# A change to a kernel

A Trainium2 kernel in Tile for eight cores. Each change is traced through the code before it is run; then its result is given, and at the end why.

## The inputs

From the reference program:

~~~python
kernel_name = 'mk_flamingo_gated_d2_seqx_r8_3b3645'
~~~

The reference program's inputs, by name, type and shape, before any split over the cores:

~~~text
x: bfloat16 [16, 100, 128]
ctx_1024: bfloat16 [16, 1444, 128]
g_xattn: bfloat16 [2]
g_ffn: bfloat16 [2]
L0_xattn_ln_m_w: bfloat16 [128]
L0_xattn_ln_m_b: bfloat16 [128]
L0_xattn_ln_l_w: bfloat16 [128]
L0_xattn_ln_l_b: bfloat16 [128]
L0_xattn_Wq: bfloat16 [128, 512]
L0_xattn_Wkv: bfloat16 [128, 1024]
L0_xattn_Wout: bfloat16 [512, 128]
L0_ffn_weight: bfloat16 [128, 128]
L0_ffn_aux_weight1: bfloat16 [128, 128]
L0_ffn_aux_weight2: bfloat16 [128, 128]
L0_ffn_bias: bfloat16 [128]
L1_xattn_Wq: bfloat16 [1024, 128]
L1_xattn_Wk: bfloat16 [1024, 128]
L1_xattn_Wv: bfloat16 [1024, 128]
L1_xattn_Wo: bfloat16 [128, 1024]
L1_xattn_bo: bfloat16 [128]
L1_ffn_W_in: bfloat16 [128, 128]
L1_ffn_in_norm_w: bfloat16 [128]
L1_ffn_Wr: bfloat16 [8, 128]
L1_ffn_expert_bias: bfloat16 [8]
L1_ffn_Wg: bfloat16 [8, 512, 128]
L1_ffn_Wu: bfloat16 [8, 512, 128]
L1_ffn_Wd: bfloat16 [8, 128, 512]
L1_ffn_enorm_w: bfloat16 [8, 128]
L1_ffn_out_norm_w: bfloat16 [128]
L1_ffn_W_out: bfloat16 [128, 128]
~~~

## The kernel

This version passes the check below.

~~~python
from contextlib import ExitStack
from concourse import mybir
F32 = mybir.dt.float32
BF = mybir.dt.bfloat16
AF = mybir.ActivationFunctionType
ALU = mybir.AluOpType
AX = mybir.AxisListType
NB = 2
NT = 100
D = 128
NK = 1444
MAIN = 1408
TAIL = NK - MAIN
NE = 8
FF = 512
EPS = 1e-5
REPS = 1.1920928955078125e-07
R128 = 128 ** 0.5
CORES = ("core_a", "core_b", "hbm")
def input_shard_spec():
    return {"x": (CORES, None, None), "ctx_1024": (CORES, None, None)}
def kernel(tc, ins, outs):
    nc = tc.nc
    with (
        tc.sbuf_pool(name="const", bufs=1) as cp,
        tc.sbuf_pool(name="work", bufs=2) as wk,
        tc.sbuf_pool(name="probs", bufs=6) as pp,
        tc.psum_pool(name="ps_m", bufs=2) as ps_m,
        nc.allow_low_precision(reason="bf16 matmul operands"),
    ):
        Kernel(tc, ins, outs[0], cp, wk, pp, ps_m).run()
class Fillers:
    def __init__(self):
        self.q = []
    def add(self, *gens):
        self.q.extend(gens)
    def advance(self, n):
        while n > 0 and self.q:
            try:
                next(self.q[0])
                n -= 1
            except StopIteration:
                self.q.pop(0)
    def drain(self):
        self.advance(10**9)
def mix(*gens):
    gens = list(gens)
    while gens:
        for g in list(gens):
            try:
                next(g)
                yield
            except StopIteration:
                gens.remove(g)
class Kernel:
    def __init__(self, tc, ins, out, cp, wk, pp, ps_m):
        self.tc, self.nc, self.ins, self.out = tc, tc.nc, ins, out
        self.cp, self.wk, self.pp = cp, wk, pp
        self.ps_m = ps_m
        self.fill = Fillers()
        self.safe = False
        self.qw1, self.x2T = {}, {}
    def m(self, shape, name, dtype=F32):
        return self.ps_m.tile(shape, dtype, tag="m", name=name)
    def s2(self, name):
        return self.ps_s.tile([128, 2, 512], F32, tag="s", name=name)
    def raw_col(self, name, eng):
        raw = self.cp.tile([128, 1], BF, name=name + "_raw")
        eng.dma_start(out=raw[:], in_=self.ins[name].rearrange("(d o) -> d o", o=1))
        return raw
    def row(self, name, n, eng):
        t = self.cp.tile([128, n], BF, name=name + "_r")
        src = self.ins[name]
        src = src[:, :].flatten() if len(src.shape) > 1 else src[:]
        eng.dma_start(out=t[:], in_=src.partition_broadcast(128))
        return t
    def cvt(self, r, name):
        t = self.cp.tile([128, 1], F32, name=name)
        self.nc.gpsimd.tensor_copy(out=t[:], in_=r[:])
        return t
    def load_ctx(self, b, eng, a, c):
        ctx = self.ins["ctx_1024"]
        if a < 11:
            eng.dma_start(
                out=self.ctx[b][:, a:c, :], in_=ctx[b, 0:MAIN, :].rearrange("(p j) d -> p j d", j=11)[:, a:c, :]
            )
        else:
            eng.dma_start(out=self.ctx[b][0:TAIL, 11, :], in_=ctx[b, MAIN:NK, :])
    def load_w1(self, n, eng):
        t = self.cp.tile([128, 8, D], BF, name="w1" + n)
        eng.dma_start(out=t[:], in_=self.ins["L1_xattn_" + n].rearrange("(k p) d -> p k d", p=128))
        self.w1[n] = t
    def startup(self):
        from concourse.masks import make_identity
        nc, cp, ins = self.nc, self.cp, self.ins
        sp, act, dve = nc.sync, nc.scalar, nc.vector
        names = {"wl": "L0_xattn_ln_l_w", "bl": "L0_xattn_ln_l_b", "wm": "L0_xattn_ln_m_w", "bm": "L0_xattn_ln_m_b"}
        self.idf = cp.tile([128, 128], F32, name="idf")
        make_identity(nc, self.idf[:])
        self.mhalf = cp.tile([128, 16], F32, name="mhalf")
        dve.memset(self.mhalf[:], -0.5)
        self.ctx = [cp.tile([128, 12, D], BF, name=f"ctx{b}") for b in range(NB)]
        self.ctxT = [cp.tile([128, 12, D], BF, name=f"ctxT{b}") for b in range(NB)]
        for b in range(NB):
            dve.memset(self.ctx[b][:, 11, :], 0.0)
        self.qTm = cp.tile([128, NB, 2, 4, NT], BF, name="qTm")
        for i in range(2):
            nc.gpsimd.memset(self.qTm[64 - 64 * i : 128 - 64 * i, :, i, :, :], 0.0)
        self.x100 = cp.tile([NT, NB, D], BF, name="x100")
        sp.dma_start(out=self.x100[:], in_=ins["x"].rearrange("b t d -> t b d"))
        self.load_ctx(0, act, 0, 4)
        raw = {"wm": self.raw_col(names["wm"], act)}
        self.wkv0 = cp.tile([128, 1024], BF, name="wkv0")
        sp.dma_start(out=self.wkv0[:], in_=ins["L0_xattn_Wkv"][:, :])
        self.wq0 = cp.tile([128, 512], BF, name="wq0")
        sp.dma_start(out=self.wq0[:], in_=ins["L0_xattn_Wq"][:, :])
        raw["wl"] = self.raw_col(names["wl"], sp)
        raw["bl"] = self.raw_col(names["bl"], sp)
        self.load_ctx(0, sp, 4, 11)
        self.load_ctx(0, sp, 11, 12)
        self.wm_r = self.row(names["wm"], D, sp)
        self.bm_r = self.row(names["bm"], D, sp)
        raw["bm"] = self.raw_col(names["bm"], sp)
        self.load_ctx(1, sp, 0, 11)
        self.load_ctx(1, sp, 11, 12)
        self.wl_r = self.row(names["wl"], D, sp)
        self.bl_r = self.row(names["bl"], D, sp)
        self.gx = self.row("g_xattn", 2, sp)
        self.gf = self.row("g_ffn", 2, sp)
        self.w1 = {}
        warm = cp.tile([128, 1], F32, name="warm")
        act.activation(out=warm[:], in_=self.mhalf[:, 0:1], func=AF.Exp)
        self.mvl = cp.tile([NT, NB, 2], F32, name="mv_lat")
        self.r2 = cp.tile([NT, NB], F32, name="r2")
        self.z = cp.tile([NT, NB, D], BF, name="zlat")
        self.lq = cp.tile([128, NB, NT], BF, name="lq")
        self.lk = cp.tile([128, NB, NT], BF, name="lk")
        self.kT = cp.tile([128, NB, 4, NT], BF, name="kT")
        self.qw = cp.tile([128, NB, 8, NT], BF, name="qw")
        self.lat = cp.tile([NT, NB, D], BF, name="lat")
        self.last_qw = {}
        self.idb = cp.tile([128, 128], BF, name="idb")
        self.ctx_alloc(0)
        self.ctx_alloc(1)
        st = cp.tile([NT, 6], F32, name="st_x0")
        dve.bn_stats(out=st[:], in_=self.x100[:, 0, :])
        dve.tensor_copy(out=self.idb[:], in_=self.idf[:])
        dve.bn_aggr(out=self.mvl[:, 0, :], in_=st[:])
        self.bn(0, 0)
        self.rsqrt(self.r2[:, 0:1], self.mvl[:, 0, 1:2], EPS * EPS, scale=1.0 + EPS)
        self.ctx_transpose(0, 0, act.copy)
        self.bn(0, 1)
        self.bn(0, 2)
        self.wm_c, self.wl_c, self.bl_c = (self.cvt(raw[k], k + "_c") for k in ("wm", "wl", "bl"))
        self.lat_z(0)
        wc = cp.tile([128, 128], BF, name="wc")
        dve.tensor_scalar(out=wc[:], in0=self.idf[:], scalar1=-1.0 / 128, scalar2=self.wm_c[:], op0=ALU.add, op1=ALU.mult)
        self.cw = cp.tile([128, 128], BF, name="cw")
        q = self.lat_q(0)
        next(q)
        self.bn(0, 3)
        pow0 = self.aggr(0, 0)
        self.wkT = cp.tile([128, 4, D], BF, name="wkT")
        t = self.m([128, 4, D], "wkT_ps")
        for k in range(4):
            nc.tensor.matmul(t[:, k, :], lhsT=self.wkv0[:, k * 128 : (k + 1) * 128], rhs=wc[:], start=True, stop=True)
        act.copy(out=self.wkT[:], in_=t[:])
        next(q)
        self.ctx_transpose(0, 4, act.copy)
        dve.scalar_tensor_tensor(out=self.cw[:], in0=self.idf[:], scalar=-1.0 / 128, in1=self.wm_r[:], op0=ALU.add, op1=ALU.mult)
        for j in range(4, 6):
            self.bn(0, j)
        for _ in q:
            pass
        self.qw_mm = self.last_mm
        self.bm_c = self.cvt(raw["bm"], "bm_c")
        self.bd = cp.tile([128, 1], F32, name="bd")
        nc.gpsimd.tensor_tensor(out=self.bd[:], in0=self.bl_c[:], in1=self.bm_c[:], op=ALU.subtract)
        self.bm_raw = raw["bm"]
        self.ctx_values(0, 0)
        for j in range(6, 8):
            self.bn(0, j)
        pow4 = self.aggr(0, 4)
        self.ctx_transpose(0, 8, act.copy)
        self.gates = [i.ins for i in (pow4, self.qw_mm, self.last_qw[0], self.last_qw[1])]
    def late_loads(self):
        nc, cp, ins = self.nc, self.cp, self.ins
        sp = nc.sync
        self.load_w1("Wq", sp)
        self.load_w1("Wk", sp)
        self.wout0 = cp.tile([128, 4, D], BF, name="wout0")
        sp.dma_start(out=self.wout0[:], in_=ins["L0_xattn_Wout"].rearrange("(k p) d -> p k d", p=128))
        self.f0 = []
        for i, n in enumerate(("L0_ffn_weight", "L0_ffn_aux_weight1", "L0_ffn_aux_weight2")):
            t = cp.tile([128, D], BF, name=f"f0_{i}")
            sp.dma_start(out=t[:], in_=ins[n][:, :])
            self.f0.append(t)
        self.fb0 = cp.tile([128, D], BF, name="fb0")
        nc.gpsimd.memset(self.fb0[:], 0.0)
        sp.dma_start(out=self.fb0[0:1, :], in_=ins["L0_ffn_bias"].rearrange("(o d) -> o d", o=1))
        bo_raw = self.raw_col("L1_xattn_bo", sp)
        self.load_w1("Wv", sp)
        self.woT1 = cp.tile([128, 8, D], BF, name="woT1")
        sp.dma_start_transpose(out=self.woT1[:], in_=ins["L1_xattn_Wo"][:, :])
        inw_raw = self.raw_col("L1_ffn_in_norm_w", sp)
        onw_raw = self.raw_col("L1_ffn_out_norm_w", sp)
        self.win = cp.tile([128, D], BF, name="win")
        sp.dma_start(out=self.win[:], in_=ins["L1_ffn_W_in"][:, :])
        self.wr = cp.tile([128, D], BF, name="wr")
        nc.gpsimd.memset(self.wr[:], 0.0)
        sp.dma_start(out=self.wr[0:NE, :], in_=ins["L1_ffn_Wr"][:, :])
        self.eb_r = self.row("L1_ffn_expert_bias", NE, sp)
        self.enw_r = self.row("L1_ffn_enorm_w", NE * D, sp)
        self.woutT = cp.tile([128, 1, D], BF, name="woutT")
        sp.dma_start_transpose(out=self.woutT[:], in_=ins["L1_ffn_W_out"][:, :])
        self.wgT = cp.tile([128, 1, NE * FF], BF, name="wgT")
        sp.dma_start_transpose(out=self.wgT[:], in_=ins["L1_ffn_Wg"].rearrange("e f d -> (e f) d"))
        self.wuT = cp.tile([128, 1, NE * FF], BF, name="wuT")
        sp.dma_start_transpose(out=self.wuT[:], in_=ins["L1_ffn_Wu"].rearrange("e f d -> (e f) d"))
        self.wdT = cp.tile([128, 4, NE * D], BF, name="wdT")
        sp.dma_start_transpose(out=self.wdT[:], in_=ins["L1_ffn_Wd"].rearrange("e d f -> (e d) f"))
        self.late_raw = dict(bo=bo_raw, inw=inw_raw, onw=onw_raw)
    def late_consts(self):
        nc, cp = self.nc, self.cp
        self.bd_r = cp.tile([128, D], F32, name="bd_r")
        nc.gpsimd.tensor_tensor(out=self.bd_r[:], in0=self.bl_r[:], in1=self.bm_r[:], op=ALU.subtract)
        self.bmb = cp.tile([128, NT], BF, name="bmb")
        nc.gpsimd.tensor_copy(out=self.bmb[:], in_=self.bm_raw[:].to_broadcast([128, NT]))
        self.ones = cp.tile([128, 128], BF, name="ones")
        nc.gpsimd.memset(self.ones[:], 1.0)
        self.sel = cp.tile([128, 256], BF, name="sel")
        nc.gpsimd.memset(self.sel[:], 0.0)
        nc.gpsimd.memset(self.sel[:, 127:128], 1.0)
        self.erow = cp.tile([128, 16, 128], BF, name="erow")
        nc.gpsimd.tensor_copy(out=self.erow[:], in_=self.idf[:, 0:16].unsqueeze(2).to_broadcast([128, 16, 128]))
        self.rd = [cp.tile([128, w], BF, name=f"rd{i}") for i, w in enumerate((NT, NT, 50, 50, 50, 50))]
        self.nrd = 0
        self.okc = cp.tile([128, 6], F32, name="okc")
        for t in self.rd:
            nc.gpsimd.memset(t[:], 1.0)
        self.cenf = cp.tile([128, D], F32, name="cenf")
        nc.gpsimd.tensor_scalar(out=self.cenf[:], in0=self.idf[:], scalar1=-1.0 / 128, scalar2=None, op0=ALU.add)
        self.tgx = cp.tile([128, 2], F32, name="tgx")
        nc.scalar.activation(out=self.tgx[:], in_=self.gx[:], func=AF.Tanh)
        self.tgf = cp.tile([128, 2], F32, name="tgf")
        nc.scalar.activation(out=self.tgf[:], in_=self.gf[:], func=AF.Tanh)
    def moe_bufs(self):
        cp = self.cp
        self.oT1, self.x3T, self.hTb, self.hTf, self.actb, self.ow = ([] for _ in range(6))
        for b in range(NB):
            for lst, name, shape, dt in (
                (self.oT1, "oT1", [128, 16, NT], BF), (self.x3T, "x3T", [128, NT], F32),
                (self.hTb, "hTb", [128, NT], BF), (self.hTf, "hTf", [128, NT], F32),
                (self.actb, "actb", [128, NE, 4, NT], BF), (self.ow, "ow", [128, NT], BF),
            ):
                lst.append(cp.tile(shape, dt, name=f"{name}_{b}"))
    def rsqrt(self, dst, src, eps, scale=None):
        nc = self.nc
        p, n = src.shape[0], src.shape[1]
        if scale is None:
            nc.vector.tensor_scalar(out=dst, in0=src, scalar1=eps, scalar2=None, op0=ALU.add)
        else:
            nc.vector.tensor_scalar(out=dst, in0=src, scalar1=scale, scalar2=eps, op0=ALU.mult, op1=ALU.add)
        return self.pow(dst)
    def pow(self, t):
        p, n = t.shape[0], t.shape[1]
        return self.nc.gpsimd.tensor_tensor(out=t, in0=t, in1=self.mhalf[0:p, 0:n], op=ALU.pow)
    def rpow(self, dst, src, eps):
        self.nc.gpsimd.tensor_scalar(out=dst, in0=src, scalar1=eps, scalar2=None, op0=ALU.add)
        return self.pow(dst)
    def stats(self, x, mv, tag):
        nc, wk = self.nc, self.wk
        st = wk.tile([128, 6], F32, name="st_" + tag, tag="st")
        p = x.shape[0]
        nc.vector.bn_stats(out=st[0:p, :], in_=x)
        nc.vector.bn_aggr(out=mv, in_=st[0:p, :])
    def norm_T(self, x, name):
        nc, wk = self.nc, self.wk
        mv = wk.tile([NT, 2], F32, name="mv_" + name, tag="mv")
        rs = wk.tile([NT, 1], F32, name="rs_" + name, tag="rs")
        self.stats(x, mv[:], name)
        self.rsqrt(rs[:], mv[:, 1:2], EPS)
        yield
        xn = wk.tile([NT, D], BF, name="xn", tag="xn")
        nc.vector.tensor_scalar(out=xn[:], in0=x, scalar1=mv[:, 0:1], scalar2=rs[:], op0=ALU.subtract, op1=ALU.mult)
        yield
        t = self.m([128, NT], "xT_ps", BF)
        nc.tensor.transpose(t[:], xn[:], self.idb[0:NT, 0:NT])
        xT = wk.tile([128, NT], BF, name="xT", tag="xT")
        nc.vector.tensor_copy(out=xT[:], in_=t[:])
        yield
        self.nT = xT
    def lat_stats(self, b):
        self.stats(self.x100[:, b, :], self.mvl[:, b, :], f"lat{b}")
        self.rsqrt(self.r2[:, b : b + 1], self.mvl[:, b, 1:2], EPS * EPS, scale=1.0 + EPS)
    def lat_z(self, b):
        self.nc.vector.tensor_scalar(
            out=self.z[:, b, :], in0=self.x100[:, b, :], scalar1=self.mvl[:, b, 0:1], scalar2=self.r2[:, b : b + 1],
            op0=ALU.subtract, op1=ALU.mult,
        )
    def lat_q(self, b):
        nc = self.nc
        zT = self.m([128, NT], "zT", BF)
        nc.tensor.transpose(zT[:], self.z[:, b, :], self.idb[0:NT, 0:NT])
        self.zT = zT
        nc.vector.tensor_scalar(
            out=self.lq[:, b, :], in0=zT[:], scalar1=self.wl_c[:], scalar2=self.bl_c[:], op0=ALU.mult, op1=ALU.add
        )
        yield
        t = self.m([128, 4, NT], "qT_ps")
        for k in range(4):
            nc.tensor.matmul(t[:, k, :], lhsT=self.wq0[:, k * 128 : (k + 1) * 128], rhs=self.lq[:, b, :], start=True, stop=True)
        nc.scalar.mul(out=self.qTm[0:64, b, 0, :, :], in_=t[0:64, :, :], mul=0.125)
        nc.vector.tensor_scalar(out=self.qTm[64:128, b, 1, :, :], in0=t[64:128, :, :], scalar1=0.125, scalar2=None, op0=ALU.mult)
        yield
        for i in range(2):
            t = self.m([128, 4, NT], "qw_ps")
            for k in range(4):
                mm = nc.tensor.matmul(t[:, k, :], lhsT=self.wkT[:, k, :], rhs=self.qTm[:, b, i, k, :], start=True, stop=True)
            eng = (nc.scalar.copy, nc.vector.tensor_copy)[i]
            self.last_mm = mm
            self.last_qw[i] = eng(out=self.qw[:, b, 4 * i : 4 * i + 4, :], in_=t[:])
            yield
    def lat_kv(self, b):
        nc = self.nc
        zT = self.m([128, NT], "zT", BF)
        nc.tensor.transpose(zT[:], self.z[:, b, :], self.idb[0:NT, 0:NT])
        nc.vector.tensor_scalar(
            out=self.lk[:, b, :], in0=zT[:], scalar1=self.wl_c[:], scalar2=self.bd[:], op0=ALU.mult, op1=ALU.add
        )
        yield
        t = self.m([128, 4, NT], "kT_ps")
        for k in range(4):
            nc.tensor.matmul(t[:, k, :], lhsT=self.wkv0[:, k * 128 : (k + 1) * 128], rhs=self.lk[:, b, :], start=True, stop=True)
        nc.vector.tensor_copy(out=self.kT[:, b, :, :], in_=t[:])
        yield
        nc.gpsimd.tensor_tensor(out=self.lat[:, b, :], in0=self.z[:, b, :], in1=self.wl_r[0:NT, :], op=ALU.mult)
        nc.gpsimd.tensor_tensor(out=self.lat[:, b, :], in0=self.lat[:, b, :], in1=self.bd_r[0:NT, :], op=ALU.add)
        yield
    def lat_b1(self):
        self.lat_stats(1)
        yield
        self.lat_z(1)
        yield
        yield from self.lat_q(1)
        yield from self.lat_kv(1)
    def ctx_transpose(self, b, j0, evac):
        nc = self.nc
        t = self.m([128, 4, 128], "cT_ps", BF)
        for j in range(j0, j0 + 4):
            nc.tensor.transpose(t[:, j - j0, :], self.ctx[b][:, j, :], self.idb[:])
        evac(out=self.ctxT[b][:, j0 : j0 + 4, :], in_=t[:])
    def ctx_alloc(self, b):
        cp = self.cp
        if b == 0:
            self.rstd, self.vz, self.cmv, self.cst = {}, {}, {}, {}
        self.cst[b] = cp.tile([128, 12, 6], F32, name=f"cst{b}")
        self.cmv[b] = cp.tile([128, 12, 2], F32, name=f"cmv{b}")
        self.rstd[b] = cp.tile([128, 12], F32, name=f"crs{b}")
        self.vz[b] = cp.tile([128, 12, D], BF, name=f"vz{b}")
    def bn(self, b, j):
        self.nc.vector.bn_stats(out=self.cst[b][:, j, :], in_=self.ctx[b][:, j, :])
    def aggr(self, b, j0):
        for j in range(j0, j0 + 4):
            self.nc.vector.bn_aggr(out=self.cmv[b][:, j, :], in_=self.cst[b][:, j, :])
        return self.rsqrt(self.rstd[b][:, j0 : j0 + 4], self.cmv[b][:, j0 : j0 + 4, 1], EPS)
    def ctx_stats(self, b, j0):
        for j in range(j0, j0 + 4):
            self.bn(b, j)
        self.aggr(b, j0)
    def ctx_values(self, b, j0):
        nc = self.nc
        t = self.m([128, 4, D], "v_ps")
        for j in range(j0, j0 + 4):
            nc.tensor.matmul(t[:, j - j0, :], lhsT=self.ctxT[b][:, j, :], rhs=self.cw[:], start=True, stop=True)
        nc.vector.tensor_tensor(
            out=self.vz[b][:, j0 : j0 + 4, :], in0=t[:], in1=self.rstd[b][:, j0 : j0 + 4].unsqueeze(2).to_broadcast([128, 4, D]),
            op=ALU.mult,
        )
    def ctx_gen(self, b, groups, transpose=True):
        nc = self.nc
        for j0 in groups:
            if transpose:
                self.ctx_transpose(b, j0, nc.scalar.copy)
            self.ctx_stats(b, j0)
            yield
            self.ctx_values(b, j0)
            yield
    def ctx_values_gen(self, b, j0):
        self.ctx_values(b, j0)
        yield
    def prep_w0(self):
        nc, cp = self.nc, self.cp
        wvT = cp.tile([128, 4, D], BF, name="wvT")
        t = self.m([128, 4, D], "wvT_ps", BF)
        for k in range(4):
            nc.tensor.transpose(t[:, k, :], self.wkv0[:, 512 + k * 128 : 512 + (k + 1) * 128], self.idb[:])
        nc.scalar.copy(out=wvT[:], in_=t[:])
        yield
        self.n0 = cp.tile([128, 8, D], BF, name="n0")
        for i in range(2):
            t = self.m([128, 4, D], "n0_ps")
            for k in range(4):
                sl = slice(64 * i, 64 * i + 64)
                nc.tensor.matmul(t[:, k, :], lhsT=wvT[sl, k, :], rhs=self.wout0[sl, k, :], start=True, stop=True)
            nc.scalar.copy(out=self.n0[:, 4 * i : 4 * i + 4, :], in_=t[:])
            yield
        t = self.m([128, D], "n0s_ps")
        for k in range(4):
            nc.tensor.matmul(t[:], lhsT=wvT[:, k, :], rhs=self.wout0[:, k, :], start=(k == 0), stop=(k == 3))
        self.n0s = cp.tile([128, D], BF, name="n0s")
        nc.vector.tensor_copy(out=self.n0s[:], in_=t[:])
        wT = cp.tile([128, 2, D], BF, name="ffT")
        t = self.m([128, 2, D], "ffT_ps", BF)
        nc.tensor.transpose(t[:, 0, :], self.f0[0][:], self.idb[:])
        nc.tensor.transpose(t[:, 1, :], self.f0[1][:], self.idb[:])
        nc.vector.tensor_copy(out=wT[:], in_=t[:])
        yield
        t = self.m([128, D], "a12_ps")
        nc.tensor.matmul(t[:], lhsT=wT[:, 1, :], rhs=self.f0[2][:], start=True, stop=True)
        a12 = cp.tile([128, D], BF, name="a12")
        nc.vector.tensor_copy(out=a12[:], in_=t[:])
        yield
        t = self.m([128, D], "wc0_ps")
        nc.tensor.matmul(t[:], lhsT=wT[:, 0, :], rhs=a12[:], start=True, stop=True)
        self.wc0 = cp.tile([128, D], BF, name="wc0")
        nc.vector.tensor_copy(out=self.wc0[:], in_=t[:])
        yield
    def heads1(self, dst, wa, wb, name):
        nc = self.nc
        for i in range(2):
            sl = slice(64 * i, 64 * i + 64)
            for k0 in (0, 4):
                t = self.m([128, 4, D], name)
                for k in range(k0, k0 + 4):
                    nc.tensor.matmul(t[:, k - k0, :], lhsT=wa[sl, k, :], rhs=wb[sl, k, :], start=True, stop=True)
                o = dst[:, i * 8 + k0 : i * 8 + k0 + 4, :]
                eng = nc.vector.tensor_copy if k0 and name == "n1_ps" else nc.scalar.copy
                eng(out=o, in_=t[:])
                yield
    def prep_m1(self):
        self.m1 = self.cp.tile([128, 16, D], BF, name="m1")
        yield from self.heads1(self.m1, self.w1["Wq"], self.w1["Wk"], "m1_ps")
        nc, cp = self.nc, self.cp
        self.bo_c = cp.tile([128, 1], F32, name="bo_c")
        nc.vector.tensor_scalar(out=self.bo_c[:], in0=self.late_raw["bo"][:], scalar1=self.tgx[:, 1:2], scalar2=None, op0=ALU.mult)
        yield
    def prep_n1(self):
        nc, cp = self.nc, self.cp
        self.n1 = cp.tile([128, 16, D], BF, name="n1")
        yield from self.heads1(self.n1, self.w1["Wv"], self.woT1, "n1_ps")
        t = self.m([128, D], "winT_ps", BF)
        nc.tensor.transpose(t[:], self.win[:], self.idb[:])
        wiT = cp.tile([128, D], F32, name="wiT")
        nc.vector.tensor_copy(out=wiT[:], in_=t[:])
        yield
        t = self.m([128, D], "cwin_ps")
        nc.tensor.matmul(t[:], lhsT=self.cenf[:], rhs=wiT[:], start=True, stop=True)
        self.cwin = cp.tile([128, D], F32, name="cwin")
        nc.vector.tensor_copy(out=self.cwin[:], in_=t[:])
        yield
        t = self.m([128, 128], "wrT_ps", BF)
        nc.tensor.transpose(t[:], self.wr[:], self.idb[:])
        self.wrT = cp.tile([128, NE], F32, name="wrT")
        nc.vector.tensor_copy(out=self.wrT[:], in_=t[:, 0:NE])
        self.inw_c = self.cvt(self.late_raw["inw"], "inw_c")
        ws = cp.tile([128, 1], F32, name="onw_s")
        nc.vector.scalar_tensor_tensor(
            out=ws[:], in0=self.late_raw["onw"][:], scalar=R128, in1=self.tgf[:, 1:2], op0=ALU.mult, op1=ALU.mult
        )
        self.woutS = cp.tile([128, D], BF, name="woutS")
        nc.vector.tensor_scalar(out=self.woutS[:], in0=self.woutT[:, 0, :], scalar1=ws[:], scalar2=None, op0=ALU.mult)
        yield
    def attend(self, steps, H, nq, oT, short=False):
        nc, wk, pp = self.nc, self.wk, self.pp
        hc = H // 2
        n = hc * nq
        ops = [self.ps_o.tile([128, n], F32, tag="o", name="o") for c in range(2)]
        accs = [
            wk.tile([128, 2, n], BF, name="accv", tag="accv"),
            wk.tile([128, 2, n], BF, name="accg", tag="accg"),
        ]
        last = len(steps) - 1
        pool_steps = {1, 4, 7} if H == 16 else {2, 5, 8}
        groups = [[i for i in range(len(steps)) if i not in pool_steps], sorted(pool_steps)]
        P = {}
        def add(i):
            g = int(i in pool_steps)
            lst, acc, eng = groups[g], accs[g], (nc.vector, nc.gpsimd)[g]
            k = lst.index(i)
            r = steps[i]["rows"]
            if k == 1:
                eng.tensor_tensor(out=acc[:], in0=P[lst[0]][:], in1=P[i][:], op=ALU.add)
            elif k > 1:
                eng.tensor_tensor(out=acc[0:r], in0=acc[0:r], in1=P[i][0:r], op=ALU.add)
        def pv(i):
            st = steps[i]
            kr = st["v"].shape[0]
            for c in range(2):
                nc.tensor.matmul(ops[c][:], lhsT=st["v"], rhs=P[i][0:kr, c, :], start=(i == 0), stop=(i == last))
            if not (short and i >= last - 1):
                add(i)
        if self.safe:
            bmx = self.row_max(steps, n)
        for i, st in enumerate(steps):
            P[i] = pp.tile([128, 2, n], BF, name="P", tag="P")
            s = self.s2("s")
            m = st["out"]
            for c in range(2):
                st["score"](s[0:m, c, 0:n], c)
            if self.safe:
                r = st["rows"]
                if r < m:
                    nc.vector.memset(P[i][:], 0.0)
                d = self.gp.tile([128, 2, n], F32, name="dif", tag="dif")
                nc.vector.scalar_tensor_tensor(
                    out=d[0:r], in0=s[0:r, :, 0:n], scalar=self.scale_of(st, r), in1=bmx[0:r], op0=ALU.mult, op1=ALU.subtract
                )
                nc.scalar.activation(out=P[i][0:r, :, :], in_=d[0:r], func=AF.Exp)
            else:
                kw = {} if st["scale"] is None else {"scale": st["scale"]}
                nc.scalar.activation(out=P[i][0:m, :, :], in_=s[0:m, :, 0:n], func=AF.Exp, **kw)
            if i > 0:
                pv(i - 1)
            yield
        pv(last)
        if not short:
            nc.vector.tensor_tensor(out=accs[0][:], in0=accs[0][:], in1=accs[1][:], op=ALU.add)
        parts = [(accs[0], 128)]
        if short:
            parts = [(accs[1], 128), (accs[0], 128), (P[last - 1], 128), (P[last], steps[last]["rows"])]
        osb = wk.tile([128, 2, n], BF, name="osb", tag="osb")
        nc.scalar.copy(out=osb[:, 0, :], in_=ops[0][:])
        nc.vector.tensor_copy(out=osb[:, 1, :], in_=ops[1][:])
        def finish():
            dps = self.m([128, nq], "den")
            for i, (acc, r) in enumerate(parts):
                acc = acc[:].rearrange("p c n -> p (c n)")
                for h in range(H):
                    nc.tensor.matmul(
                        dps[:], lhsT=self.sel[0:r, 127 - h : 255 - h], rhs=acc[0:r, h * nq : (h + 1) * nq],
                        start=(i == 0 and h == 0), stop=(i == len(parts) - 1 and h == H - 1),
                    )
            slot = self.nrd
            rd = self.rd[slot]
            self.nrd += 1
            nc.vector.reciprocal(out=rd[0:H, 0:nq], in_=dps[0:H, :])
            yield
            for c in range(2):
                r = self.m([128, n], "rbc")
                for h in range(hc):
                    nc.tensor.matmul(
                        r[:, h * nq : (h + 1) * nq], lhsT=self.erow[:, c * hc + h, :], rhs=rd[:, 0:nq], start=True, stop=True
                    )
                nc.vector.tensor_tensor(
                    out=oT[:, c * hc : (c + 1) * hc, :], in0=osb[:, c, :].rearrange("p (h q) -> p h q", h=hc),
                    in1=r[:].rearrange("p (h q) -> p h q", h=hc), op=ALU.mult,
                )
                yield
            if not self.safe and slot < 5:
                self.check(slot)
                yield
        self.fill.q.insert(0, finish())
    def scale_of(self, st, r):
        sc = st["scale"]
        return 1.0 if sc is None else sc if isinstance(sc, float) else sc[0:r]
    def row_max(self, steps, n):
        from concourse import bass_isa
        nc, gp = self.nc, self.gp
        mx = gp.tile([128, 2, n], F32, name="mx", tag="mx")
        nc.vector.memset(mx[:], -3.0e38)
        for st in steps:
            s = self.s2("s")
            m, r = st["out"], st["rows"]
            for c in range(2):
                st["score"](s[0:m, c, 0:n], c)
            nc.vector.scalar_tensor_tensor(
                out=mx[0:r], in0=s[0:r, :, 0:n], scalar=self.scale_of(st, r), in1=mx[0:r], op0=ALU.mult, op1=ALU.max
            )
        bmx = gp.tile([128, 2, n], F32, name="bmx", tag="bmx")
        nc.gpsimd.partition_all_reduce(bmx[:], mx[:], channels=128, reduce_op=bass_isa.ReduceOp.max)
        return bmx
    def attn0(self, b):
        nc = self.nc
        steps = []
        for j in range(12):
            def score(s, c, j=j):
                nc.tensor.matmul(s, lhsT=self.ctxT[b][:, j, :], rhs=self.qw[:, b, 4 * c : 4 * c + 4, :], start=True, stop=True)
            steps.append(dict(rows=128 if j < 11 else TAIL, out=128, score=score,
                              scale=self.rstd[b][:, j : j + 1], v=self.vz[b][:, j, :]))
        def score_lat(s, c):
            for k in range(4):
                nc.tensor.matmul(
                    s[:, k * NT : (k + 1) * NT], lhsT=self.kT[:, b, k, :],
                    rhs=self.qTm[:, b, c, k, :], start=True, stop=True,
                )
        steps.insert(11, dict(rows=NT, out=NT, score=score_lat, scale=None, v=self.lat[:, b, :]))
        self.oT0 = self.wk.tile([128, 8, NT], BF, name="oT0", tag="oT0")
        return self.attend(steps, 8, NT, self.oT0)
    def attn1(self, b, q0, q1, short=False):
        nc = self.nc
        steps = []
        for j in range(12):
            def score(s, c, j=j):
                nc.tensor.matmul(s, lhsT=self.ctxT[b][:, j, :], rhs=self.qw1[b][:, 8 * c : 8 * c + 8, q0:q1], start=True, stop=True)
            steps.append(dict(rows=128 if j < 11 else TAIL, out=128, score=score, scale=0.125, v=self.ctx[b][:, j, :]))
        return self.attend(steps, 16, q1 - q0, self.oT1[b][:, :, q0:q1], short)
    def post0(self, b, oT):
        nc, wk, cp = self.nc, self.wk, self.cp
        y = self.m([NT, D], "y0")
        for h in range(8):
            nc.tensor.matmul(y[:], lhsT=oT[:, h, :], rhs=self.n0[:, h, :], start=(h == 0), stop=False)
        nc.tensor.matmul(y[:], lhsT=self.bmb[:], rhs=self.n0s[:], start=False, stop=True)
        x1 = wk.tile([NT, D], F32, name="x1", tag="x1")
        nc.vector.scalar_tensor_tensor(
            out=x1[:], in0=y[:], scalar=self.tgx[0:NT, 0:1], in1=self.x100[:, b, :], op0=ALU.mult, op1=ALU.add
        )
        yield
        yield from self.norm_T(x1[:], f"f{b}")
        h = self.m([NT, D], "h0")
        nc.tensor.matmul(h[:], lhsT=self.nT[:], rhs=self.wc0[:], start=True, stop=False)
        nc.tensor.matmul(h[:], lhsT=self.ones[:, 0:NT], rhs=self.fb0[:], start=False, stop=True)
        th = wk.tile([NT, D], F32, name="th", tag="th")
        nc.scalar.activation(out=th[:], in_=h[:], func=AF.Tanh)
        yield
        x2 = wk.tile([NT, D], F32, name="x2", tag="x2")
        nc.vector.scalar_tensor_tensor(out=x2[:], in0=th[:], scalar=self.tgf[0:NT, 0:1], in1=x1[:], op0=ALU.mult, op1=ALU.add)
        yield
        yield from self.norm_T(x2[:], f"q{b}")
        if not self.safe:
            self.qw1[b] = cp.tile([128, 16, NT], BF, name=f"qw1_{b}")
            self.x2T[b] = cp.tile([128, NT], F32, name=f"x2T_{b}")
        qw = self.qw1[b]
        qT = self.nT
        for h0 in range(0, 16, 4):
            t = self.m([128, 4, NT], "qw1_ps")
            for k in range(4):
                nc.tensor.matmul(t[:, k, :], lhsT=self.m1[:, h0 + k, :], rhs=qT[:], start=True, stop=True)
            nc.vector.tensor_copy(out=qw[:, h0 : h0 + 4, :], in_=t[:])
            yield
        t = self.m([128, NT], "x2T_ps")
        nc.tensor.transpose(t[:], x2[:], self.idf[0:NT, 0:NT])
        x2T = self.x2T[b]
        nc.vector.tensor_scalar(out=x2T[:], in0=t[:], scalar1=self.bo_c[:], scalar2=None, op0=ALU.add)
        yield
    def chain(self, b):
        nc, wk = self.nc, self.wk
        n, q = NT, slice(0, NT)
        oT, x3T, hTb, hTf = (l[b] for l in (self.oT1, self.x3T, self.hTb, self.hTf))
        yT = self.m([128, n], "yT")
        for h in range(16):
            nc.tensor.matmul(yT[:], lhsT=self.n1[:, h, :], rhs=oT[:, h, q], start=(h == 0), stop=(h == 15))
        nc.vector.scalar_tensor_tensor(
            out=x3T[:, q], in0=yT[:], scalar=self.tgx[:, 1:2], in1=self.x2T[b][:, q], op0=ALU.mult, op1=ALU.add
        )
        yield
        u = self.m([NT, D], "u")
        nc.tensor.matmul(u[:], lhsT=x3T[:], rhs=self.cwin[:], start=True, stop=True)
        xt = self.m([NT, D], "x3n")
        nc.tensor.transpose(xt[:], x3T[:], self.idf[:])
        ss = wk.tile([NT, 1], F32, name="ss", tag="ss")
        junk = wk.tile([NT, D], BF, name="junk", tag="junk")
        nc.scalar.activation(out=junk[:], in_=u[:], func=AF.Square, accum_out=ss[:])
        mv = wk.tile([NT, 2], F32, name="mv3", tag="mv")
        self.stats(xt[:], mv[:], "m")
        x3 = wk.tile([NT, D], F32, name="x3", tag="x3")
        nc.vector.tensor_copy(out=x3[:], in_=xt[:])
        rs = wk.tile([NT, 1], F32, name="rsh", tag="rsh")
        nc.vector.tensor_scalar(out=rs[:], in0=mv[:, 1:2], scalar1=REPS, scalar2=REPS * EPS, op0=ALU.mult, op1=ALU.add)
        nc.vector.scalar_tensor_tensor(out=rs[:], in0=ss[:], scalar=1.0 / 128, in1=rs[:], op0=ALU.mult, op1=ALU.add)
        self.pow(rs[:])
        yield
        usb = wk.tile([NT, D], F32, name="usb", tag="usb")
        nc.vector.tensor_scalar(out=usb[:], in0=u[:], scalar1=rs[:], scalar2=None, op0=ALU.mult)
        yield
        hT = self.m([128, n], "hT_ps")
        nc.tensor.transpose(hT[:], usb[:], self.idf[0:NT, 0:NT])
        nc.vector.tensor_scalar(out=hTb[:, q], in0=hT[:], scalar1=self.inw_c[:], scalar2=None, op0=ALU.mult)
        nc.scalar.mul(out=hTf[:, q], in_=hT[:], mul=self.inw_c[:])
        yield
        gate = wk.tile([NT, NE], F32, name="gate", tag="gate")
        lg = self.m([NT, NE], "lg")
        nc.tensor.matmul(lg[:], lhsT=hTf[:], rhs=self.wrT[:], start=True, stop=True)
        lb = wk.tile([NT, NE], F32, name="lb", tag="lb")
        nc.vector.tensor_tensor(out=lb[:], in0=lg[:], in1=self.eb_r[0:NT, :], op=ALU.add)
        top = wk.tile([NT, NE], F32, name="top", tag="top")
        nc.vector.max(out=top[:], in_=lb[:])
        mk = wk.tile([NT, NE], F32, name="mk", tag="mk")
        nc.vector.tensor_scalar(out=mk[:], in0=lb[:], scalar1=top[:, 1:2], scalar2=R128, op0=ALU.is_ge, op1=ALU.mult)
        ml = wk.tile([NT, NE], F32, name="ml", tag="ml")
        sm = wk.tile([NT, 1], F32, name="sm", tag="sm")
        nc.vector.scalar_tensor_tensor(out=ml[:], in0=lg[:], scalar=-0.5 / R128, in1=mk[:], op0=ALU.mult, op1=ALU.mult)
        nc.vector.tensor_reduce(out=sm[:], in_=ml[:], axis=AX.X, op=ALU.add)
        tg = wk.tile([NT, NE], F32, name="tg", tag="tg")
        nc.scalar.activation(out=tg[:], in_=lg[:], func=AF.Tanh, bias=sm[:])
        nc.vector.scalar_tensor_tensor(out=gate[:], in0=tg[:], scalar=1.0, in1=mk[:], op0=ALU.add, op1=ALU.mult)
        self.moe_in[b] = (gate, x3)
        yield
    def moe(self, b, check_at=-1):
        nc, wk = self.nc, self.wk
        n, q = NT, slice(0, NT)
        hTb, actb = (l[b] for l in (self.hTb, self.actb))
        gate, _ = self.moe_in[b]
        oss = wk.tile([NT, NE], F32, name="oss", tag="oss")
        co = wk.tile([NT, NE], F32, name="co", tag="co")
        rw = wk.tile([NT, NE, D], BF, name="rw", tag="rw")
        dg = wk.tile([NT, NE, NT], BF, name="dg", tag="dg")
        def gu(e):
            g, u = (self.ps_g.tile([128, 4, n], F32, tag="g", name=f"gu{i}") for i in range(2))
            for t, w in ((g, self.wgT), (u, self.wuT)):
                for k in range(4):
                    o = e * FF + k * 128
                    self.last_mm = nc.tensor.matmul(t[:, k, :], lhsT=w[:, 0, o : o + 128], rhs=hTb[:], start=True, stop=True)
            a = wk.tile([128, 4, n], F32, name="am", tag="am", bufs=3)
            nc.scalar.activation(out=a[:], in_=g[:], func=AF.Silu)
            self.last_mult = nc.vector.tensor_tensor(out=actb[:, e, :, :], in0=a[:], in1=u[:], op=ALU.mult).ins
        oe = {}
        def down(e):
            oe[e] = t = self.ps_e.tile([NT, D], F32, tag="e", name="oe")
            for k in range(4):
                self.last_mm = nc.tensor.matmul(t[:], lhsT=actb[:, e, k, :], rhs=self.wdT[:, k, e * D : (e + 1) * D], start=(k == 0), stop=(k == 3))
            j2 = wk.tile([NT, D], BF, name="junk2", tag="junk2")
            nc.scalar.activation(out=j2[:], in_=t[:], func=AF.Square, accum_out=oss[:, e : e + 1])
            nc.vector.tensor_tensor(out=rw[:, e, :], in0=t[:], in1=self.enw_r[0:NT, e * D : (e + 1) * D], op=ALU.mult)
        def coef(a, c):
            self.rpow(co[:, a:c], oss[:, a:c], 128 * REPS)
            nc.gpsimd.tensor_tensor(out=co[:, a:c], in0=co[:, a:c], in1=gate[:, a:c], op=ALU.mult)
        def diag(a, c):
            for e in range(a, c):
                nc.vector.tensor_scalar(out=dg[:, e, :], in0=self.idb[0:NT, 0:NT], scalar1=co[:, e : e + 1], scalar2=None, op0=ALU.mult)
        gu(0)
        yield
        gu(1)
        yield
        for e in range(NE):
            down(e)
            if e + 2 < NE:
                gu(e + 2)
            if e == check_at:
                with self.tc.issue_after(self.last_mult):
                    self.check_all()
            if e == 2:
                coef(0, 3)
            if e == 4:
                diag(0, 3)
                coef(3, 5)
            if e == 6:
                diag(3, 5)
                coef(5, 7)
            yield
        coef(7, 8)
        diag(5, 8)
        yield
        self.moe_rw[b] = rw, dg
    def moe_out(self, b, after):
        nc, wk = self.nc, self.wk
        n = NT
        rw, dg = self.moe_rw[b]
        ow = self.ow[b]
        x3 = self.moe_in[b][1]
        with self.tc.issue_after(after):
            o = self.m([128, n], "moT")
            om = self.m([NT, D], "moN")
            for a, c in ((0, 5), (5, 7), (7, 8)):
                for e in range(a, c):
                    nc.tensor.matmul(o[:], lhsT=rw[:, e, :], rhs=dg[:, e, :], start=(e == 0), stop=(e == NE - 1))
                for e in range(a, c):
                    nc.tensor.matmul(om[:], lhsT=dg[:, e, :], rhs=rw[:, e, :], start=(e == 0), stop=(e == NE - 1))
        nc.vector.tensor_copy(out=ow[:], in_=o[:])
        s2 = wk.tile([NT, 1], F32, name="s2", tag="s2")
        j2 = wk.tile([NT, D], BF, name="junk2", tag="junk2")
        nc.scalar.activation(out=j2[:], in_=om[:], func=AF.Square, accum_out=s2[:])
        yield
        sh = self.m([NT, D], "shat")
        nc.tensor.matmul(sh[:], lhsT=ow[:], rhs=self.woutS[:], start=True, stop=True)
        ro = wk.tile([NT, 1], F32, name="ro", tag="ro")
        self.rpow(ro[:], s2[:], 4 * 128 * REPS)
        yield
        nc.vector.scalar_tensor_tensor(out=self.mine[:, b, :], in0=sh[:], scalar=ro[:], in1=x3[:], op0=ALU.mult, op1=ALU.add)
        yield
    def check(self, i):
        nc, wk = self.nc, self.wk
        t = self.rd[i]
        w = t.shape[1]
        lo = wk.tile([128, NT], F32, name="lo", tag="lo")
        nc.gpsimd.tensor_scalar(out=lo[:, 0:w], in0=t[:], scalar1=1.0e-30, scalar2=None, op0=ALU.is_ge)
        hi = wk.tile([128, NT], F32, name="hi", tag="hi")
        nc.gpsimd.tensor_scalar(out=hi[:, 0:w], in0=t[:], scalar1=1.0e25, scalar2=None, op0=ALU.is_le)
        nc.gpsimd.tensor_tensor(out=lo[:, 0:w], in0=lo[:, 0:w], in1=hi[:, 0:w], op=ALU.mult)
        nc.vector.tensor_reduce(out=self.okc[:, i : i + 1], in_=lo[:, 0:w], axis=AX.X, op=ALU.min)
    def check_all(self):
        nc, cp = self.nc, self.cp
        self.check(5)
        ok = cp.tile([128, 1], BF, name="ok")
        nc.vector.tensor_reduce(out=ok[:], in_=self.okc[:], axis=AX.X, op=ALU.min)
        t = self.m([1, 1], "okn")
        nc.tensor.matmul(t[:], lhsT=ok[:], rhs=self.ones[:, 0:1], start=True, stop=True)
        self.okn = cp.tile([1, 1], mybir.dt.int32, name="okn")
        nc.vector.tensor_copy(out=self.okn[:], in_=t[:])
    def again(self):
        self.safe = True
        self.nrd = 0
        fill = self.fill
        def go(*gens):
            for g in gens:
                for _ in g:
                    pass
                fill.drain()
        with self.tc.psum_pool(name="ps_s2", bufs=2) as self.ps_s, self.tc.psum_pool(name="ps_o2", bufs=2) as self.ps_o:
            for b in range(NB):
                go(self.attn0(b))
                go(self.post0(b, self.oT0))
            for b in range(NB):
                go(self.attn1(b, 0, 50), self.attn1(b, 50, 100))
        with self.tc.psum_pool(name="ps_g2", bufs=4) as self.ps_g, self.tc.psum_pool(name="ps_e2", bufs=2) as self.ps_e:
            for b in range(NB):
                go(self.chain(b), self.moe(b))
                go(self.moe_out(b, self.last_mm.ins))
    def stage(self, main, rate):
        owed = 0.0
        for _ in main:
            owed += rate
            k = int(owed)
            owed -= k
            self.fill.advance(k)
    def run(self):
        tc, nc, cp, fill = self.tc, self.nc, self.cp, self.fill
        self.mine = cp.tile([NT, NB, D], BF, name="mine")
        every = cp.tile([NT, 8, NB * D], BF, name="every")
        with tc.psum_pool(name="ps_s", bufs=2) as self.ps_s, tc.psum_pool(name="ps_o", bufs=2) as self.ps_o:
            ET = mybir.EngineType
            with tc.manual_schedule(engines={ET.SP, ET.PE, ET.DVE, ET.Activation, ET.Pool}):
                self.startup()
            self.late_loads()
            self.moe_bufs()
            self.moe_in, self.moe_rw = {}, {}
            with ExitStack() as es:
                for ins in self.gates:
                    es.enter_context(tc.issue_after(ins))
                self.late_consts()
                fill.add(
                    self.ctx_values_gen(0, 4), self.ctx_gen(0, (8,), False), self.lat_kv(0), self.lat_b1(),
                    self.ctx_gen(1, (0, 4, 8)), self.prep_w0(),
                )
                self.stage(self.attn0(0), 2.0)
                fill.add(mix(self.post0(0, self.oT0), self.prep_m1()))
                self.stage(self.attn0(1), 2.0)
            fill.drain()
            fill.add(mix(self.post0(1, self.oT0), self.prep_n1()))
            self.stage(self.attn1(0, 0, 50), 1.5)
            self.stage(self.attn1(0, 50, 100), 1.5)
            fill.drain()
            fill.add(self.chain(0))
            self.stage(self.attn1(1, 0, 50), 1.0)
            self.stage(self.attn1(1, 50, 100, True), 1.0)
            fill.drain()
        with tc.psum_pool(name="ps_g", bufs=4, reuse_waits="tile") as self.ps_g, tc.psum_pool(name="ps_e", bufs=2, reuse_waits="tile") as self.ps_e:
            tail = Fillers()
            tail.add(self.moe(0))
            for _ in self.chain(1):
                tail.advance(2)
            tail.drain()
            for i, _ in enumerate(self.moe(1, 5)):
                if i == 3:
                    tail.add(self.moe_out(0, self.last_mm.ins))
                if i > 3:
                    tail.advance(1)
            tail.add(self.moe_out(1, self.last_mm.ins))
            tail.drain()
        okn = nc.values_load(self.okn[0:1, 0:1], min_val=0, max_val=128)
        with tc.If(okn < 128, preferred_fallthrough_block=False):
            with tc.sbuf_pool(name="guard", bufs=1) as self.gp:
                self.again()
        mine = self.mine[:].rearrange("p g d -> p (g d)")
        with tc.collective(replica_groups=[list(range(8))], shared_outs=[every[:]], sems=1) as cc:
            (recv,) = cc.sems
            cc.remote_dma_broadcast_einops(every[:], mine, remote_sem=recv, repeat="R p f -> S p R f")
            cc.wait_inc(recv, 16, acquire=[every[:]])
        nc.sync.dma_start(
            out=self.out.rearrange("(r g) p d -> p r g d", r=8, g=NB),
            in_=every[:].rearrange("p r (g d) -> p r g d", g=NB),
        )
~~~

## The check

Each version is built for the chip and then run in the instruction-level simulator with its race detector on. The run must end, and the outputs must be finite and agree with the reference within bounds. A version can fail by a data race, a semaphore race, a deadlock, NaN or inf, wrong values, a read of memory that it has not written, or a refusal by the build. The simulator fills memory that was never written with NaN and refuses most reads of bytes that still belong to an earlier tile. Tile gives a tile its slot at its first write; tiles of one tag take their slots in the order in which the code first writes them, while other ready work may be reordered; a deadlock over slots is found when the kernel is built. The race detector takes semaphore waits and drains, with what follows from them, as order. Queue order serves between TensorE's matmuls and transposes, except in the row-tile case below; on another engine it does not order a compute instruction's write after an earlier compute instruction's read, whatever the distance. It also counts as data races, when nothing orders them, two engines on one PSUM bank and 32-partition quadrant, reads included; two matmuls from different row tiles of one tiling mode into one bank and quadrant; and two Pool instructions in which different Q7 cores both read or both write the same 16 partitions, the cores being counted from each operand's start partition. A wait on an engine's compute instruction covers its earlier compute instructions. Most reads of SBUF or PSUM bytes last written under another tensor's name are refused, padding included.

## Change 1, to the kernel above

~~~diff
--- before.py
+++ after.py
@@ -292,7 +292,7 @@
         self.nT = xT
     def lat_stats(self, b):
         self.stats(self.x100[:, b, :], self.mvl[:, b, :], f"lat{b}")
-        self.rsqrt(self.r2[:, b : b + 1], self.mvl[:, b, 1:2], EPS * EPS, scale=1.0 + EPS)
+        return self.rsqrt(self.r2[:, b : b + 1], self.mvl[:, b, 1:2], EPS * EPS, scale=1.0 + EPS)
     def lat_z(self, b):
         self.nc.vector.tensor_scalar(
             out=self.z[:, b, :], in0=self.x100[:, b, :], scalar1=self.mvl[:, b, 0:1], scalar2=self.r2[:, b : b + 1],
@@ -338,8 +338,6 @@
         nc.gpsimd.tensor_tensor(out=self.lat[:, b, :], in0=self.lat[:, b, :], in1=self.bd_r[0:NT, :], op=ALU.add)
         yield
     def lat_b1(self):
-        self.lat_stats(1)
-        yield
         self.lat_z(1)
         yield
         yield from self.lat_q(1)
@@ -367,7 +365,7 @@
     def ctx_stats(self, b, j0):
         for j in range(j0, j0 + 4):
             self.bn(b, j)
-        self.aggr(b, j0)
+        return self.aggr(b, j0)
     def ctx_values(self, b, j0):
         nc = self.nc
         t = self.m([128, 4, D], "v_ps")
@@ -489,10 +487,11 @@
             lst, acc, eng = groups[g], accs[g], (nc.vector, nc.gpsimd)[g]
             k = lst.index(i)
             r = steps[i]["rows"]
-            if k == 1:
-                eng.tensor_tensor(out=acc[:], in0=P[lst[0]][:], in1=P[i][:], op=ALU.add)
-            elif k > 1:
-                eng.tensor_tensor(out=acc[0:r], in0=acc[0:r], in1=P[i][0:r], op=ALU.add)
+            for c in (slice(0, 1), slice(1, 2)) if g else (slice(0, 2),):
+                if k == 1:
+                    eng.tensor_tensor(out=acc[:, c], in0=P[lst[0]][:, c], in1=P[i][:, c], op=ALU.add)
+                elif k > 1:
+                    eng.tensor_tensor(out=acc[0:r, c], in0=acc[0:r, c], in1=P[i][0:r, c], op=ALU.add)
         def pv(i):
             st = steps[i]
             kr = st["v"].shape[0]
@@ -528,7 +527,7 @@
             nc.vector.tensor_tensor(out=accs[0][:], in0=accs[0][:], in1=accs[1][:], op=ALU.add)
         parts = [(accs[0], 128)]
         if short:
-            parts = [(accs[1], 128), (accs[0], 128), (P[last - 1], 128), (P[last], steps[last]["rows"])]
+            parts = [(accs[1], 128), (accs[0], 128), (P[last - 1], steps[last - 1]["rows"]), (P[last], steps[last]["rows"])]
         osb = wk.tile([128, 2, n], BF, name="osb", tag="osb")
         nc.scalar.copy(out=osb[:, 0, :], in_=ops[0][:])
         nc.vector.tensor_copy(out=osb[:, 1, :], in_=ops[1][:])
@@ -580,7 +579,7 @@
         bmx = gp.tile([128, 2, n], F32, name="bmx", tag="bmx")
         nc.gpsimd.partition_all_reduce(bmx[:], mx[:], channels=128, reduce_op=bass_isa.ReduceOp.max)
         return bmx
-    def attn0(self, b):
+    def attn0(self, b, short=False):
         nc = self.nc
         steps = []
         for j in range(12):
@@ -596,7 +595,7 @@
                 )
         steps.insert(11, dict(rows=NT, out=NT, score=score_lat, scale=None, v=self.lat[:, b, :]))
         self.oT0 = self.wk.tile([128, 8, NT], BF, name="oT0", tag="oT0")
-        return self.attend(steps, 8, NT, self.oT0)
+        return self.attend(steps, 8, NT, self.oT0, short)
     def attn1(self, b, q0, q1, short=False):
         nc = self.nc
         steps = []
@@ -636,7 +635,8 @@
             t = self.m([128, 4, NT], "qw1_ps")
             for k in range(4):
                 nc.tensor.matmul(t[:, k, :], lhsT=self.m1[:, h0 + k, :], rhs=qT[:], start=True, stop=True)
-            nc.vector.tensor_copy(out=qw[:, h0 : h0 + 4, :], in_=t[:])
+            eng = nc.scalar.copy if h0 % 8 else nc.vector.tensor_copy
+            eng(out=qw[:, h0 : h0 + 4, :], in_=t[:])
             yield
         t = self.m([128, NT], "x2T_ps")
         nc.tensor.transpose(t[:], x2[:], self.idf[0:NT, 0:NT])
@@ -837,12 +837,15 @@
             with ExitStack() as es:
                 for ins in self.gates:
                     es.enter_context(tc.issue_after(ins))
+                pows = [self.ctx_stats(0, 8), self.lat_stats(1)]
+                for p in pows:
+                    es.enter_context(tc.issue_after(p.ins))
                 self.late_consts()
                 fill.add(
-                    self.ctx_values_gen(0, 4), self.ctx_gen(0, (8,), False), self.lat_kv(0), self.lat_b1(),
+                    self.ctx_values_gen(0, 4), self.ctx_values_gen(0, 8), self.lat_kv(0), self.lat_b1(),
                     self.ctx_gen(1, (0, 4, 8)), self.prep_w0(),
                 )
-                self.stage(self.attn0(0), 2.0)
+                self.stage(self.attn0(0, True), 2.0)
                 fill.add(mix(self.post0(0, self.oT0), self.prep_m1()))
                 self.stage(self.attn0(1), 2.0)
             fill.drain()
~~~

### Trace

1. The hunks, in order.
 - `lat_stats` now returns the Pool `pow` on `r2[:, b:b+1]`.
 - `lat_b1` loses `self.lat_stats(1)` and one yield.
 - `ctx_stats` returns `aggr`'s result.
 - `add` in `attend` splits Pool adds into halves `c = 0:1` and `1:2` of `acc`, `P` (tags `accg`, `P`).
 - `parts` for `short` uses `steps[last - 1]["rows"]` in place of 128.
 - `attn0` takes `short` and passes it on.
 - `post0` evacuates `qw1_ps` on ScalarE for some `h0` (tag `m`, tile `qw1_{b}`).
 - `run` emits `ctx_stats(0, 8)` and `lat_stats(1)` before `late_consts`, enters `issue_after` on both pows, replaces `ctx_gen(0, (8,), False)` by `ctx_values_gen(0, 8)`, and makes `attn0(0)` short.

2. Is what the new `run` code calls `.ins` on really an instruction object? `lat_stats` returns `self.rsqrt(...)`, which ends `return self.pow(dst)`, which returns the result of `nc.gpsimd.tensor_tensor`. `ctx_stats` returns `aggr`, which returns `self.rsqrt(...)`. `pow4` takes the same route and has `.ins` read in `self.gates`. The types agree.

3. Are the inputs of the moved statistics written? `ctx_stats(0, 8)` reads `ctx[0][:, 8..11, :]`. Slots 8 to 10 come from `load_ctx(0, sp, 4, 11)`. Slot 11 is zeroed over 128 partitions and then filled on 36 by `load_ctx(0, sp, 11, 12)`. `cst`, `cmv` and `rstd` come from `ctx_alloc(0)`; startup covers `bn(0, 0..7)` and `aggr` at 0 and 4, so columns 8 to 11 are new. `lat_stats(1)` reads `x100[:, 1, :]`, loaded whole, and writes `mvl[:, 1, :]` and `r2[:, 1:2]`. `lat_z(1)` reads both later in emission order. `ctxT[0]` for 8 to 11 comes from the third startup `ctx_transpose`. The `st` tile has tag `st` with two slots, freed by its own `bn_aggr`. All reads have writers.

4. Can the new queue edges close a cycle? `issue_after` orders the instructions traced in the block on the Pool queue behind each pow. A pow needs DVE's `bn_stats`, `bn_aggr` and `tensor_scalar`, which need SP loads issued in startup and sit behind `last_qw[1]`, also startup. No `late_consts` instruction feeds them. The `late_loads` memsets of `fb0` and `wr`, on which SP loads wait, are traced outside the block and carry no such edge. The two pows carry no edge against each other: both are created before the loop enters the contexts. Every edge points back to work that needs nothing later.

5. Does the filler schedule still emit each producer before its reader? Yields now are: values4 1, values8 1, `lat_kv(0)` 3, `lat_b1` 1 + 4 + 3 = 8, `ctx_gen(1)` 6, `prep_w0` 6, in all 25. `attn0(0)` yields 13 times at rate 2.0, giving 26 advances, so all 25 are emitted and the last advance finds an exhausted generator and pops it. First trip: after i=0, `vz[0]` 4..7 and 8..11 are both emitted; their first readers are `pv(4)` and `pv(8)`, emitted at i=5 and i=9. `lat_kv(0)` is finished after i=2, and step 11 reads `kT` and `lat`. `rstd[0][:, 8:12]` is emitted before the attention begins. All readers follow.

6. Are the split Pool adds legal and complete? `pool_steps` is {2, 5, 8} for H=8. At i=2, k=0, nothing. At i=5, k=1: two adds write `acc[:, 0:1]` and `acc[:, 1:2]`, each 128 x 1 x 400, covering the tile. At i=8, k=2, r=128: each half is added in place. For H=16, {1, 4, 7} runs the same with n=400. When g is 0 the single slice is 0:2, the whole tile. Every operand starts at partition 0, so each Q7 core keeps its own 16 partitions; the Trainium skill's GPSIMD page warns only where a different core wrote what is read. All operands are SBUF. No gap.

7. Does the short denominator count every key once in `attn0(0)`? `last` is 12. `if not (short and i >= last - 1)` omits adds for 11 and 12. `accs[0]` holds 0,1,3,4,6,7,9,10; `accs[1]` holds 2,5,8. `parts` adds `P[11]` with 100 rows and `P[12]` with `TAIL` = 36. The eleven full tiles, the latents and the tail make 13 terms, each once.
 Step 11 writes only `P[i][0:m]` with m=100; would the old constant 128 have read unwritten rows? Yes, but the new entry is `steps[last - 1]["rows"]` = 100, and the matmul slices both `sel[0:r]` and `acc[0:r]`. For short `attn1`, `last - 1` is 10 with 128 rows, unchanged.

8. Does the `den` accumulation behave in PSUM? `dps` is [128, 100] in one bank, 32 matmuls, `start` only at i=0, h=0 and `stop` at i=3, h=7. Each writes all 128 output partitions and 100 columns, so the cleared bits cover the written region; other tiles of tag `m` are in other banks. Contractions over 128, 100 and 36 rows all start at partition 0, so none lies in another row tile of one mode. `sel` column h is the column of ones. `rd[0:8]` is written as before.

9. Do the longer-lived `P` and `acc` tiles block slots? `finish` goes to the head of the queue and is first advanced after `attn0(1)`'s i=0. `P[11]` and `P[12]` are allocations 11 and 12 of six slots, so in strict rotation they would be wanted back by allocations 17 and 18, `attn0(1)`'s steps 4 and 5. The `den` matmuls are emitted by step 0 and need only `accs`, `P`, `sel` and one `m` slot, all from earlier work. `accv` and `accg` have two slots: `attn0(1)` takes the second, and `attn1(0, 0, 50)` reuses the first after `den`. No wait points forward.

10. What of the removed accumulation `accs[0] + accs[1]`? Under `short` it is skipped, and `accs[1]` is a matmul part directly; its dependency moves from DVE to TensorE, which Tile derives from the access.

11. Can the ScalarE evacuation conflict in PSUM or SBUF? `h0 % 8` is 0, 4, 0, 4 for 0, 4, 8, 12, so ScalarE copies 4..7 and 12..15. Each `t` is its own bank with a single reader, waiting on its four matmuls. The writes to `qw` are disjoint slices, fp32 PSUM to bf16 SBUF. `attn1` reads all 16 heads after all four.

12. Is the guard path affected? `again` calls `self.attn0(b)` with `short` False, and `attn1` likewise, so the full sum is used. The split Pool add and the alternate copy apply there with the same shapes. `lat_b1` and `ctx_stats` are not called there.

13. Weighing: no fault has been found. The riskiest new access is the matmul over `P[11]`, whose rows 100 to 127 are not written; it is closed by `(P[last - 1], steps[last - 1]["rows"])`. Next come the pow edges, closed by step 4. The forecast is that this version passes.

Verdict before the run: it passes the check (chance of passing: 90 in 100).

### Result

The version passed the check.

## Why change 1 passed

A near version read memory that it had not written, or went out of bounds:

~~~text
concourse.bass_interp.WorkerFailure: Worker process crashed during simulation: 1 (exit code 1), 2 (exit code 1), 3 (exit code 1), 4 (exit code 1), 5 (exit code 1), 6 (exit code 1), 7 (exit code 1), 8 (exit code 1)
Worker 1 raised RuntimeError: Attempt to read data for sbuf tensor P_609 (id: 119) accessed memory that's potentially conflicting with
- P_414 (line 505, id: 108)
(The other workers' errors are in this exception's `raised`, and on stderr.)
~~~

From that version to this one:

~~~diff
--- before.py
+++ after.py
@@ -528,5 +528,5 @@
         parts = [(accs[0], 128)]
         if short:
-            parts = [(accs[1], 128), (accs[0], 128), (P[last - 1], 128), (P[last], steps[last]["rows"])]
+            parts = [(accs[1], 128), (accs[0], 128), (P[last - 1], steps[last - 1]["rows"]), (P[last], steps[last]["rows"])]
         osb = wk.tile([128, 2, n], BF, name="osb", tag="osb")
         nc.scalar.copy(out=osb[:, 0, :], in_=ops[0][:])
~~~

The place where it could most easily have broken is the short denominator of `attn0(0, True)`. With 13 steps, `last - 1` is step 11, the latent step: `rows=NT, out=NT`, so `nc.scalar.activation(out=P[i][0:m, :, :], ...)` writes only 100 of the tile's 128 partitions. `pv` does not call `add` for steps 11 and 12 under `short`, so `finish` reads `P[11]` itself as a matmul operand, `acc[0:r, ...]`. The entry `(P[last - 1], steps[last - 1]["rows"])` makes r = 100, exactly the rows written.

The near version differs only in that entry, with 128 instead. Its matmul then read partitions 100 to 127 of a `P` slot that earlier belonged to another `P` tile, and the message says so: `P_609` "potentially conflicting with" `P_414`. The message gives no step, but the entry changes a matmul only in `attn0(0, True)`, since the short `attn1` gets 128 either way, so `P_609` is step 11's tile there; `P_414` is another tile of the same tag. The deciding rule is the check's: most reads of bytes last written under another tensor's name are refused.

In the kernel before the change the constant 128 was harmless because only `attn1` was short, where `last - 1` is step 10 with `out=128`.

Dropping the merge of `accs[1]` loses nothing: it enters `parts` directly, and steps 11 and 12 enter as their own tiles.

On a chip. No chip run of this version is shown, and a pass in the simulator leaves that open.

The trace in hindsight. The forecast was right. Step 7 decided it: it asked whether the old 128 would read unwritten rows of `P[11]` and closed it with `steps[last - 1]["rows"]` = 100. The near run confirms that hazard.

Step 9 counts right: "by allocations 17 and 18, `attn0(1)`'s steps 4 and 5". `attn0(0)` makes allocations 0 to 12, so 17 and 18 are `attn0(1)`'s steps 4 and 5 counting from 13: the numbers hold. Step 8's "32 matmuls" is 4 parts times 8 heads and holds; step 5's 25 yields hold. Step 4 rested on how `issue_after` orders a queue, which the printed code does not show; the pass settles that the build finds no cycle there.

To carry over. When a flag that drops a final sum and reads the last tiles directly is extended to another step list, check each such tile's written row count in that list against the rows the new reader takes.
